# Start-up transposes of the first embedding tile: PSUM destinations and pacing between TensorE and ScalarE

A Trainium2 kernel in raw Bass, reviewed for correctness before it was run.

## The reference

~~~python
import numpy as np
import jax
import jax.numpy as jnp
def _softmax(x, axis=-1):
    return jax.nn.softmax(x, axis=axis)
def _gelu(x):
    return jax.nn.gelu(x, approximate=True)
def _silu(x):
    return jax.nn.silu(x)
def _sigmoid(x):
    return jax.nn.sigmoid(x)
def _layernorm(x, axis=-1, eps=1e-05):
    m = jnp.mean(x, axis=axis, keepdims=True)
    v = jnp.var(x, axis=axis, keepdims=True)
    return (x - m) / jnp.sqrt(v + eps)
def _scatter_add(tgt, idx, src, axis=0):
    return tgt.at[idx].add(src)
def _segment_sum(src, seg, n):
    return jax.ops.segment_sum(src, seg, n)
kernel_name = 'mk_dlrm_tower_d1_rec_r8_f91a1b'
def setup_inputs(seed: int=0):
    np.random.seed(seed)
    _w = jnp.asarray
    def _rec_inputs():
        import jax
        import jax.numpy as jnp
        _tk = jax.random.key(seed)
        dense_ctx = jax.random.normal(jax.random.fold_in(_tk, 190), (2048, 16), jnp.float32)
        ids = jnp.stack([jax.random.randint(jax.random.fold_in(_tk, 200 + f), (2048,), 0, v, jnp.int32) for f, v in enumerate([1000, 1000, 125000, 12500, 12500, 1000, 125000, 12500, 125000, 12500, 1000, 1250, 125000, 125000, 1000, 12500, 125000, 1000, 1250, 1250, 125000, 125000, 12500, 12500, 1000, 1000, 125000, 1250, 125000, 125000, 12500, 12500, 1000, 125000, 1000, 125000, 12500, 1000, 12500])], axis=1)
        tbl_0 = 0.05 * jax.random.normal(jax.random.fold_in(_tk, 500 + 0), (1000, 16), jnp.float32)
        tbl_1 = 0.05 * jax.random.normal(jax.random.fold_in(_tk, 500 + 1), (1000, 16), jnp.float32)
        tbl_2 = 0.05 * jax.random.normal(jax.random.fold_in(_tk, 500 + 2), (125000, 16), jnp.float32)
        tbl_3 = 0.05 * jax.random.normal(jax.random.fold_in(_tk, 500 + 3), (12500, 16), jnp.float32)
        tbl_4 = 0.05 * jax.random.normal(jax.random.fold_in(_tk, 500 + 4), (12500, 16), jnp.float32)
        tbl_5 = 0.05 * jax.random.normal(jax.random.fold_in(_tk, 500 + 5), (1000, 16), jnp.float32)
        tbl_6 = 0.05 * jax.random.normal(jax.random.fold_in(_tk, 500 + 6), (125000, 16), jnp.float32)
        tbl_7 = 0.05 * jax.random.normal(jax.random.fold_in(_tk, 500 + 7), (12500, 16), jnp.float32)
        tbl_8 = 0.05 * jax.random.normal(jax.random.fold_in(_tk, 500 + 8), (125000, 16), jnp.float32)
        tbl_9 = 0.05 * jax.random.normal(jax.random.fold_in(_tk, 500 + 9), (12500, 16), jnp.float32)
        tbl_10 = 0.05 * jax.random.normal(jax.random.fold_in(_tk, 500 + 10), (1000, 16), jnp.float32)
        tbl_11 = 0.05 * jax.random.normal(jax.random.fold_in(_tk, 500 + 11), (1250, 16), jnp.float32)
        tbl_12 = 0.05 * jax.random.normal(jax.random.fold_in(_tk, 500 + 12), (125000, 16), jnp.float32)
        tbl_13 = 0.05 * jax.random.normal(jax.random.fold_in(_tk, 500 + 13), (125000, 16), jnp.float32)
        tbl_14 = 0.05 * jax.random.normal(jax.random.fold_in(_tk, 500 + 14), (1000, 16), jnp.float32)
        tbl_15 = 0.05 * jax.random.normal(jax.random.fold_in(_tk, 500 + 15), (12500, 16), jnp.float32)
        tbl_16 = 0.05 * jax.random.normal(jax.random.fold_in(_tk, 500 + 16), (125000, 16), jnp.float32)
        tbl_17 = 0.05 * jax.random.normal(jax.random.fold_in(_tk, 500 + 17), (1000, 16), jnp.float32)
        tbl_18 = 0.05 * jax.random.normal(jax.random.fold_in(_tk, 500 + 18), (1250, 16), jnp.float32)
        tbl_19 = 0.05 * jax.random.normal(jax.random.fold_in(_tk, 500 + 19), (1250, 16), jnp.float32)
        tbl_20 = 0.05 * jax.random.normal(jax.random.fold_in(_tk, 500 + 20), (125000, 16), jnp.float32)
        tbl_21 = 0.05 * jax.random.normal(jax.random.fold_in(_tk, 500 + 21), (125000, 16), jnp.float32)
        tbl_22 = 0.05 * jax.random.normal(jax.random.fold_in(_tk, 500 + 22), (12500, 16), jnp.float32)
        tbl_23 = 0.05 * jax.random.normal(jax.random.fold_in(_tk, 500 + 23), (12500, 16), jnp.float32)
        tbl_24 = 0.05 * jax.random.normal(jax.random.fold_in(_tk, 500 + 24), (1000, 16), jnp.float32)
        tbl_25 = 0.05 * jax.random.normal(jax.random.fold_in(_tk, 500 + 25), (1000, 16), jnp.float32)
        tbl_26 = 0.05 * jax.random.normal(jax.random.fold_in(_tk, 500 + 26), (125000, 16), jnp.float32)
        tbl_27 = 0.05 * jax.random.normal(jax.random.fold_in(_tk, 500 + 27), (1250, 16), jnp.float32)
        tbl_28 = 0.05 * jax.random.normal(jax.random.fold_in(_tk, 500 + 28), (125000, 16), jnp.float32)
        tbl_29 = 0.05 * jax.random.normal(jax.random.fold_in(_tk, 500 + 29), (125000, 16), jnp.float32)
        tbl_30 = 0.05 * jax.random.normal(jax.random.fold_in(_tk, 500 + 30), (12500, 16), jnp.float32)
        tbl_31 = 0.05 * jax.random.normal(jax.random.fold_in(_tk, 500 + 31), (12500, 16), jnp.float32)
        tbl_32 = 0.05 * jax.random.normal(jax.random.fold_in(_tk, 500 + 32), (1000, 16), jnp.float32)
        tbl_33 = 0.05 * jax.random.normal(jax.random.fold_in(_tk, 500 + 33), (125000, 16), jnp.float32)
        tbl_34 = 0.05 * jax.random.normal(jax.random.fold_in(_tk, 500 + 34), (1000, 16), jnp.float32)
        tbl_35 = 0.05 * jax.random.normal(jax.random.fold_in(_tk, 500 + 35), (125000, 16), jnp.float32)
        tbl_36 = 0.05 * jax.random.normal(jax.random.fold_in(_tk, 500 + 36), (12500, 16), jnp.float32)
        tbl_37 = 0.05 * jax.random.normal(jax.random.fold_in(_tk, 500 + 37), (1000, 16), jnp.float32)
        tbl_38 = 0.05 * jax.random.normal(jax.random.fold_in(_tk, 500 + 38), (12500, 16), jnp.float32)
        _rk = jax.random.fold_in(_tk, 7)
        W_top1 = 0.0606339 * jax.random.normal(jax.random.fold_in(_tk, 801), (272, 512), jnp.float32)
        W_top2 = 0.0441942 * jax.random.normal(jax.random.fold_in(_tk, 802), (512, 256), jnp.float32)
        W_top3 = 0.0625 * jax.random.normal(jax.random.fold_in(_tk, 803), (256, 1), jnp.float32)
        b_top1 = jnp.zeros((512,), jnp.float32)
        b_top2 = jnp.zeros((256,), jnp.float32)
        return (dense_ctx, ids, tbl_0, tbl_1, tbl_2, tbl_3, tbl_4, tbl_5, tbl_6, tbl_7, tbl_8, tbl_9, tbl_10, tbl_11, tbl_12, tbl_13, tbl_14, tbl_15, tbl_16, tbl_17, tbl_18, tbl_19, tbl_20, tbl_21, tbl_22, tbl_23, tbl_24, tbl_25, tbl_26, tbl_27, tbl_28, tbl_29, tbl_30, tbl_31, tbl_32, tbl_33, tbl_34, tbl_35, tbl_36, tbl_37, tbl_38, W_top1, b_top1, W_top2, b_top2, W_top3)
    dense_ctx, ids, tbl_0, tbl_1, tbl_2, tbl_3, tbl_4, tbl_5, tbl_6, tbl_7, tbl_8, tbl_9, tbl_10, tbl_11, tbl_12, tbl_13, tbl_14, tbl_15, tbl_16, tbl_17, tbl_18, tbl_19, tbl_20, tbl_21, tbl_22, tbl_23, tbl_24, tbl_25, tbl_26, tbl_27, tbl_28, tbl_29, tbl_30, tbl_31, tbl_32, tbl_33, tbl_34, tbl_35, tbl_36, tbl_37, tbl_38, W_top1, b_top1, W_top2, b_top2, W_top3 = _rec_inputs()
    def _L0_rec_setup():
        import jax, jax.numpy as jnp
        import numpy as np
        NUM_FIELD = 39
        CIN_SIZE = [128, 128]
        EMBED_DIM = 16
        BATCH = 256
        key = jax.random.key(seed)
        k1, k2, k3 = jax.random.split(key, 3)
        x_emb = jax.random.normal(k1, (BATCH, NUM_FIELD, EMBED_DIM), dtype=jnp.float32)
        W0 = jax.random.normal(k2, (CIN_SIZE[0], NUM_FIELD * NUM_FIELD), dtype=jnp.float32) * 0.02
        W1 = jax.random.normal(k3, (CIN_SIZE[1], CIN_SIZE[0] * NUM_FIELD), dtype=jnp.float32) * 0.02
        return {'x_emb': x_emb, 'W0': W0, 'W1': W1}
    _L0_rec_all = _L0_rec_setup()
    _L0_rec_in = {k: v for k, v in _L0_rec_all.items() if k in ('W0', 'W1')}
    del _L0_rec_all
    return {'dense_ctx': dense_ctx, 'ids': ids, 'tbl_0': tbl_0, 'tbl_1': tbl_1, 'tbl_2': tbl_2, 'tbl_3': tbl_3, 'tbl_4': tbl_4, 'tbl_5': tbl_5, 'tbl_6': tbl_6, 'tbl_7': tbl_7, 'tbl_8': tbl_8, 'tbl_9': tbl_9, 'tbl_10': tbl_10, 'tbl_11': tbl_11, 'tbl_12': tbl_12, 'tbl_13': tbl_13, 'tbl_14': tbl_14, 'tbl_15': tbl_15, 'tbl_16': tbl_16, 'tbl_17': tbl_17, 'tbl_18': tbl_18, 'tbl_19': tbl_19, 'tbl_20': tbl_20, 'tbl_21': tbl_21, 'tbl_22': tbl_22, 'tbl_23': tbl_23, 'tbl_24': tbl_24, 'tbl_25': tbl_25, 'tbl_26': tbl_26, 'tbl_27': tbl_27, 'tbl_28': tbl_28, 'tbl_29': tbl_29, 'tbl_30': tbl_30, 'tbl_31': tbl_31, 'tbl_32': tbl_32, 'tbl_33': tbl_33, 'tbl_34': tbl_34, 'tbl_35': tbl_35, 'tbl_36': tbl_36, 'tbl_37': tbl_37, 'tbl_38': tbl_38, 'W_top1': W_top1, 'b_top1': b_top1, 'W_top2': W_top2, 'b_top2': b_top2, 'W_top3': W_top3, 'L0_rec_W0': _L0_rec_in['W0'], 'L0_rec_W1': _L0_rec_in['W1']}
def reference(dense_ctx, ids, tbl_0, tbl_1, tbl_2, tbl_3, tbl_4, tbl_5, tbl_6, tbl_7, tbl_8, tbl_9, tbl_10, tbl_11, tbl_12, tbl_13, tbl_14, tbl_15, tbl_16, tbl_17, tbl_18, tbl_19, tbl_20, tbl_21, tbl_22, tbl_23, tbl_24, tbl_25, tbl_26, tbl_27, tbl_28, tbl_29, tbl_30, tbl_31, tbl_32, tbl_33, tbl_34, tbl_35, tbl_36, tbl_37, tbl_38, W_top1, b_top1, W_top2, b_top2, W_top3, L0_rec_W0, L0_rec_W1):
    import jax
    import jax.numpy as jnp
    def _L0_rec_ref(x_emb, W0, W1):
        import jax, jax.numpy as jnp
        import numpy as np
        NUM_FIELD = 39
        CIN_SIZE = [128, 128]
        EMBED_DIM = 16
        BATCH = 256
        B, F, D = x_emb.shape
        x = x_emb
        outs = []
        for W in (W0, W1):
            last = x.shape[1]
            inter = (x[:, :, None, :] * x_emb[:, None, :, :]).reshape(B, last * F, D)
            x = jnp.einsum('bid,hi->bhd', inter, W)
            outs.append(x.sum(axis=-1))
        return jnp.concatenate(outs, axis=-1)
    e = jnp.stack([tbl_0[ids[:, 0]], tbl_1[ids[:, 1]], tbl_2[ids[:, 2]], tbl_3[ids[:, 3]], tbl_4[ids[:, 4]], tbl_5[ids[:, 5]], tbl_6[ids[:, 6]], tbl_7[ids[:, 7]], tbl_8[ids[:, 8]], tbl_9[ids[:, 9]], tbl_10[ids[:, 10]], tbl_11[ids[:, 11]], tbl_12[ids[:, 12]], tbl_13[ids[:, 13]], tbl_14[ids[:, 14]], tbl_15[ids[:, 15]], tbl_16[ids[:, 16]], tbl_17[ids[:, 17]], tbl_18[ids[:, 18]], tbl_19[ids[:, 19]], tbl_20[ids[:, 20]], tbl_21[ids[:, 21]], tbl_22[ids[:, 22]], tbl_23[ids[:, 23]], tbl_24[ids[:, 24]], tbl_25[ids[:, 25]], tbl_26[ids[:, 26]], tbl_27[ids[:, 27]], tbl_28[ids[:, 28]], tbl_29[ids[:, 29]], tbl_30[ids[:, 30]], tbl_31[ids[:, 31]], tbl_32[ids[:, 32]], tbl_33[ids[:, 33]], tbl_34[ids[:, 34]], tbl_35[ids[:, 35]], tbl_36[ids[:, 36]], tbl_37[ids[:, 37]], tbl_38[ids[:, 38]]], axis=1)
    z = _L0_rec_ref(e, L0_rec_W0, L0_rec_W1)
    z = z.reshape(z.shape[0], -1)
    h = jnp.concatenate([z, dense_ctx], axis=1)
    h = jnp.maximum(h @ W_top1 + b_top1, 0.0)
    h = jnp.maximum(h @ W_top2 + b_top2, 0.0)
    y = h @ W_top3
    return y
_drawn_inputs = setup_inputs
def setup_inputs(seed=0):
    import zlib
    import numpy as np
    out = dict(_drawn_inputs(seed))
    spreads = {'b_top1': (0.0, 0.1), 'b_top2': (0.0, 0.1)}
    factors = {'tbl_0': 8.0,
     'tbl_1': 8.0,
     'tbl_2': 8.0,
     'tbl_3': 8.0,
     'tbl_4': 8.0,
     'tbl_5': 8.0,
     'tbl_6': 8.0,
     'tbl_7': 8.0,
     'tbl_8': 8.0,
     'tbl_9': 8.0,
     'tbl_10': 8.0,
     'tbl_11': 8.0,
     'tbl_12': 8.0,
     'tbl_13': 8.0,
     'tbl_14': 8.0,
     'tbl_15': 8.0,
     'tbl_16': 8.0,
     'tbl_17': 8.0,
     'tbl_18': 8.0,
     'tbl_19': 8.0,
     'tbl_20': 8.0,
     'tbl_21': 8.0,
     'tbl_22': 8.0,
     'tbl_23': 8.0,
     'tbl_24': 8.0,
     'tbl_25': 8.0,
     'tbl_26': 8.0,
     'tbl_27': 8.0,
     'tbl_28': 8.0,
     'tbl_29': 8.0,
     'tbl_30': 8.0,
     'tbl_31': 8.0,
     'tbl_32': 8.0,
     'tbl_33': 8.0,
     'tbl_34': 8.0,
     'tbl_35': 8.0,
     'tbl_36': 8.0,
     'tbl_37': 8.0,
     'tbl_38': 8.0,
     'L0_rec_W1': 8.0}
    for name, (base, spread) in spreads.items():
        noise = np.random.default_rng([zlib.crc32(name.encode()), seed]).standard_normal(out[name].shape)
        drawn = base * np.exp(spread * noise) if base else spread * noise
        out[name] = jnp.asarray(drawn.astype(out[name].dtype))
    for name, factor in factors.items():
        out[name] = (out[name] * factor).astype(out[name].dtype)
    return out
~~~

## The kernel before

This version passed the check below.

~~~python
import numpy as np
import concourse.bass as bass
from concourse import mybir
from contextlib import ExitStack
F = 39
D = 16
B = 2048
H = 128
SHIFTS = (F + 1) // 2
PER_TILE = 3
KT = -(-SHIFTS // PER_TILE)
ROWS = PER_TILE * F
TB = 128
TILES = B // TB
CB = 32
COLS = CB * D
CPT = TB // CB
TPI = 2
CPI = CPT * TPI
NB = TB * TPI
ITERS = B // NB
Q = COLS // 128
QB = CB // Q
FO = F + 1
ET = 4
DPB = D // ET
H1, H2 = 512, 256
M1, M2 = H1 // 128, H2 // 128
ET_STEPS = ((2, 4), (2, 5), (2, 6), (3, 0))
MLP1_STEPS = ((6, 5), (6, 6), (7, 0), (7, 2), (7, 3), (7, 4))
MLP2_STEPS = ((0, 1), (0, 2), (0, 3), (0, 4))
MLP3_STEP = (0, 6)
DENSE_STEP = (4, 2)
LO_RING = 2
RING = 3
BY_DMA = 3
BY_PE = KT - BY_DMA
REPS = BY_PE
CYCLE = ROWS + KT
REP_BANKS = 2
GAP = 32
ITEMS_AT = ((3,), (4,), (5,), (), (6,), (), ())
LAYER1 = ((0, 2, 1, 1, 1, 1, 1), (1, 1, 1, 1, 0, 0, 0), *3 * ((2, 1, 1, 1, 1, 1, 1),), (1, 1, 1, 1, 0, 0, 0))
def after(engine, semaphore, value):
    if isinstance(value, int) and value <= 0:
        return
    engine.wait_ge(semaphore, value)
def held_in_slot(c, k):
    return 2 if c == 0 and k < 2 else RING
def rows_of(k):
    return sum(k + n * KT < SHIFTS for n in range(PER_TILE)) * F
def fields_at(c, k):
    if not 1 <= c <= len(LAYER1):
        return range(0)
    first = sum(map(sum, LAYER1[:c - 1])) + sum(LAYER1[c - 1][:k])
    return range(first, first + LAYER1[c - 1][k])
def rep_bank(c, item):
    return (c * REPS + item) % REP_BANKS
def rep_before(c, item):
    bank, back = rep_bank(c, item), 0
    while True:
        item -= 1
        if item < 0:
            item, c, back = REPS - 1, (c - 1) % CPI, back + 1
        if rep_bank(c, item) == bank:
            return back, item
def chunk_after(it, c):
    return (it, c + 1) if c + 1 < CPI else (it + 1, 0)
def chunk_before(it, c):
    return (it, c - 1) if c else (it - 1, CPI - 1)
def cin_tower(nc, dense_t, ids, tables, w_top1, b_top1, w_top2, b_top2, w_top3, w0, w1,
              select, identity, e_scratch, out):
    f32, f32r, i32 = mybir.dt.float32, mybir.dt.float32r, mybir.dt.int32
    ALU = mybir.AluOpType
    ACT = mybir.ActivationFunctionType
    ctx = ExitStack()
    with ctx:
        def sb(name, shape, dt=f32):
            return ctx.enter_context(nc.sbuf_tensor(name, shape, dt))
        def ps(name, shape, dt=f32):
            return ctx.enter_context(nc.psum_tensor(name, shape, dt))
        def sem(name):
            return ctx.enter_context(nc.semaphore(name))
        SELECTED = CYCLE
        select_r = sb("select_r", [2 * FO, SELECTED], f32r)
        ident = sb("ident", [128, 128])
        w0_hi = sb("w0_hi", [ROWS, KT, H], f32r)
        w0_lo = sb("w0_lo", [ROWS, KT, H], f32r)
        w1T = sb("w1T", [H, F, H])
        wt1_cin = sb("wt1_cin", [128, 2, H1])
        wt1_dense = sb("wt1_dense", [3 * GAP, H1], f32r)
        wt2 = sb("wt2", [128, M1, H2])
        wt3 = sb("wt3", [128, M2])
        bias1 = sb("bias1", [128, M1])
        bias2 = sb("bias2", [128, M2])
        ids_sb = [sb(f"ids_sb{n}", [128, F], i32) for n in range(2)]
        e_rows = [sb(f"e_rows{n}", [128, F * D]) for n in range(2)]
        e_parts = sb("e_parts", [128, D, 2, FO])
        eT = [sb(f"eT{n}", [2 * FO, TB, D], f32r) for n in range(2)]
        cycle = [sb(f"cycle{n}", [CYCLE, COLS]) for n in range(2)]
        left = [sb(f"left{n}", [ROWS, COLS]) for n in range(2)]
        shifted = sb("shifted", [ROWS, BY_DMA, COLS])
        products = sb("products", [ROWS, RING, COLS])
        product_hi = sb("product_hi", [ROWS, RING, COLS], f32r)
        product_lo = sb("product_lo", [ROWS, LO_RING, COLS], f32r)
        x1 = sb("x1", [H, COLS])
        x1T_hi = sb("x1T_hi", [128, Q, H], f32r)
        x1T_lo = sb("x1T_lo", [128, Q, H], f32r)
        e_diag = [sb(f"e_diag{n}", [128, QB, Q, 2, FO], f32r) for n in range(2)]
        G = sb("G", [H, FO, 2 * NB])
        staging = G[:, :, :].rearrange("p f b -> p (f b)")
        w0_both = staging[0:ROWS, 0:2 * KT * H].rearrange("p (a k h) -> p a k h", a=2, k=KT)
        w0_sum = w0_both[:, 0, :, :]
        wt1_dense_f = staging[0:3 * GAP, 2 * KT * H + SELECTED:2 * KT * H + SELECTED + H1]
        select_f = staging[0:2 * FO, 2 * KT * H:2 * KT * H + SELECTED]
        dense_parts = sb("dense_parts", [3 * GAP, NB], f32r)
        h1 = sb("h1", [128, M1, NB])
        h2 = sb("h2", [128, M2, NB])
        z2 = h2[:, 1, :]
        dense_now = h2[0:3 * GAP, 0, :]
        y = h2[0:1, 1, :]
        rep_ps = [ps(f"rep_ps{n}", [128, COLS]) for n in range(REP_BANKS)]
        x1_ps = [ps(f"x1_ps{n}", [H, COLS]) for n in range(2)]
        aux_ps = ps("aux_ps", [128, 512])
        g_ps = [ps(f"g_ps{n}", [128, QB * FO]) for n in range(2)]
        mlp_ps = ps("mlp_ps", [128, 2, NB])
        consts_loaded = sem("consts_loaded")
        w0_loaded = sem("w0_loaded")
        w1_loaded = sem("w1_loaded")
        dense_loaded = sem("dense_loaded")
        dense_hi_ready = sem("dense_hi_ready")
        dense_split = sem("dense_split")
        zeroed = sem("zeroed")
        wt1_dense_loaded = sem("wt1_dense_loaded")
        wt1_dense_split = sem("wt1_dense_split")
        mlp_loaded = sem("mlp_loaded")
        select_ready = sem("select_ready")
        w0_step = sem("w0_step")
        w0_split = sem("w0_split")
        ids_loaded = [sem(f"ids_loaded{n}") for n in range(2)]
        gathered = [sem(f"gathered{n}") for n in range(2)]
        tiles_begun = sem("tiles_begun")
        e_hi_ready = sem("e_hi_ready")
        split_done = sem("split_done")
        eT_in_ps = sem("eT_in_ps")
        eT_ready = sem("eT_ready")
        cycle_in_ps = sem("cycle_in_ps")
        cycle_ready = sem("cycle_ready")
        left_ready = sem("left_ready")
        rep_in_ps = sem("rep_in_ps")
        shifted_ready = [sem(f"shifted_ready{n}") for n in range(BY_DMA)]
        product_ready = sem("product_ready")
        hi_ready = sem("hi_ready")
        lo_ready = sem("lo_ready")
        contracted = sem("contracted")
        x1_ready = sem("x1_ready")
        e_stored = sem("e_stored")
        e_diag_ready = [sem(f"e_diag_ready{n}") for n in range(2)]
        x1T_in_ps = sem("x1T_in_ps")
        x1T_hi_ready = sem("x1T_hi_ready")
        x1T_lo_ready = sem("x1T_lo_ready")
        g_in_ps = sem("g_in_ps")
        e_diag_free = sem("e_diag_free")
        g_ready = sem("g_ready")
        z2_in_ps = sem("z2_in_ps")
        z2_ready = sem("z2_ready")
        h1_in_ps = sem("h1_in_ps")
        h1_ready = sem("h1_ready")
        h2_in_ps = sem("h2_in_ps")
        h2_ready = sem("h2_ready")
        y_in_ps = sem("y_in_ps")
        y_ready = sem("y_ready")
        y_stored = sem("y_stored")
        block = ctx.enter_context(nc.Block())
        @block.sync
        def _(sp):
            for slot in range(TPI):
                sp.dma_start(ids_sb[slot][:, :], ids[slot * TB:(slot + 1) * TB, :]).then_inc(ids_loaded[slot], 16)
            sp.dma_start(ident[:, :], identity).then_inc(consts_loaded, 16)
            sp.dma_start(select_f, select).then_inc(consts_loaded, 16)
            sp.dma_start(w0_both, w0).then_inc(w0_loaded, 16)
            sp.wait_ge(zeroed, 1)
            for n in range(3):
                sp.dma_start(wt1_dense_f[n * GAP:n * GAP + D, :], w_top1[2 * H:2 * H + D, :]).then_inc(wt1_dense_loaded, 16)
            sp.dma_start(w1T[:, :, :], w1).then_inc(w1_loaded, 16)
            sp.dma_start(wt1_cin[:, :, :], w_top1[0:2 * H, :].rearrange("(k p) n -> p k n", p=128)).then_inc(mlp_loaded, 16)
            sp.dma_start(wt2[:, :, :], w_top2.rearrange("(k p) n -> p k n", p=128)).then_inc(mlp_loaded, 16)
            sp.dma_start(wt3[:, :], w_top3).then_inc(mlp_loaded, 16)
            sp.dma_start(bias1[:, :], b_top1).then_inc(mlp_loaded, 16)
            sp.dma_start(bias2[:, :], b_top2).then_inc(mlp_loaded, 16)
            def store_parts(t, first_row):
                sp.wait_ge(split_done, t + 1)
                sp.dma_start(e_scratch[bass.ds(first_row, TB), :, :], e_parts[:, :, :, :].rearrange("b d q f -> b d (q f)")).then_inc(e_stored, 16)
            def spread(it, c):
                g = it * CPI + c
                if isinstance(it, int) and g == 0:
                    sp.wait_ge(e_stored, 16)
                sp.wait_ge(e_diag_free, g + 1)
                rows = e_scratch[bass.ds(it * NB + c * CB, CB), :, :].rearrange("(q b) d x -> b d q x", b=QB)
                for b in range(QB):
                    sp.dma_start(e_diag[c % 2][b * D:(b + 1) * D, b, :, :, :].rearrange("p q a f -> p q (a f)").bitcast(f32),
                                 rows[b]).then_inc(e_diag_ready[c % 2], 16)
            def rotate(it, c):
                sp.wait_ge(cycle_ready, it * CPI + c + 1)
                for n in range(PER_TILE):
                    start = -n * KT % F
                    sp.dma_start(left[c % 2][n * F:(n + 1) * F, :], cycle[c % 2][start:start + F, :]).then_inc(left_ready, 16)
            def shift_rows(it, c):
                after(sp, product_ready, (it * CPI + c) * KT)
                for k in range(BY_PE, KT):
                    rows = rows_of(k)
                    sp.dma_start(shifted[0:rows, k - BY_PE, :], cycle[c % 2][k:k + rows, :]).then_inc(shifted_ready[k - BY_PE], 16)
            def load_dense(it):
                after(sp, dense_split, it)
                for n in range(3 * GAP // D):
                    sp.dma_start(dense_now[n * D:(n + 1) * D, :], dense_t[:, bass.ds(it * NB, NB)]).then_inc(dense_loaded, 16)
            def store_y(it):
                sp.wait_ge(y_ready, it + 1)
                sp.dma_start(out.rearrange("b o -> o b")[:, bass.ds(it * NB, NB)], y[:, :]).then_inc(y_stored, 16)
            def body(it, first=False, second=False, final=False):
                for c in range(CPI):
                    has_next = not (final and c == CPI - 1)
                    if has_next:
                        rotate(*chunk_after(it, c))
                    spread(it, c)
                    if has_next:
                        shift_rows(*chunk_after(it, c))
                    if c % CPT == 2 and not (final and c >= CPT):
                        store_parts(it * TPI + c // CPT + 1, it * NB + (c // CPT + 1) * TB)
                    if c == 0 and not first and not second:
                        store_y(it - 2)
                    if c == 2 and not first:
                        load_dense(it - 1)
                    if c % CPT == 0 and not final:
                        slot = c // CPT
                        sp.wait_ge(gathered[slot], (it + 1) * (16 * F))
                        sp.dma_start(ids_sb[slot][:, :], ids[bass.ds((it + 1) * NB + slot * TB, TB), :]).then_inc(ids_loaded[slot], 16)
            store_parts(0, 0)
            rotate(0, 0)
            shift_rows(0, 0)
            body(0, first=True)
            body(1, second=True)
            with sp.Fori(2, ITERS - 1) as it:
                body(it)
            body(ITERS - 1, final=True)
            store_y(ITERS - 2)
            load_dense(ITERS - 1)
            store_y(ITERS - 1)
            sp.wait_ge(y_stored, 16 * ITERS)
        @block.gpsimd
        def _(pool):
            def body(it):
                for slot in range(TPI):
                    pool.wait_ge(ids_loaded[slot], it * 16 + 16)
                    after(pool, split_done, (it - 1) * TPI + slot + 1)
                    pool.sem_inc(tiles_begun, 1)
                    for f in range(F):
                        nc.gpsimd.indirect_dma_start(
                            out=e_rows[slot][:, f * D:(f + 1) * D], out_offset=None, in_=tables[f],
                            in_offset=bass.IndirectOffsetOnAxis(ap=ids_sb[slot][:, f:f + 1], axis=0),
                        ).then_inc(gathered[slot], 16)
            body(0)
            with pool.Fori(1, ITERS) as it:
                body(it)
        @block.tensor
        def _(pe):
            def columns(c):
                return eT[c // CPT][:, :, :].rearrange("r b d -> r (b d)")[:, c % CPT * COLS:(c % CPT + 1) * COLS]
            def transpose_e(t, n):
                pe.wait_ge(split_done, t + 1)
                after(pe, eT_ready, t * ET + n)
                for m in range(DPB):
                    last = nc.tensor.transpose(aux_ps[0:2 * FO, m * TB:(m + 1) * TB],
                                               e_parts[:, n * DPB + m, :, :].rearrange("b q f -> b (q f)"), ident[:, :])
                last.then_inc(eT_in_ps, 1)
            def replicate(it, c, item):
                g = it * CPI + c
                if item == 0 and c % CPT == 0:
                    pe.wait_ge(eT_ready, (it * TPI + c // CPT + 1) * ET)
                back, before = rep_before(c, item)
                if before == 0:
                    after(pe, cycle_ready, g - back + 1)
                else:
                    after(pe, product_ready, (g - back) * KT + before + 1)
                rows = rows_of(item) if item else CYCLE
                nc.tensor.matmul(rep_ps[rep_bank(c, item)][0:rows, :], select_r[:, item:item + rows], columns(c),
                                 start=True, stop=True).then_inc(rep_in_ps if item else cycle_in_ps, 1)
            def contract(it, c, k):
                g = it * CPI + c
                if k == 0:
                    after(pe, x1_ready, g - 1)
                pe.wait_ge(hi_ready, g * KT + k + 1)
                rows, slot = rows_of(k), (c * KT + k) % RING
                nc.tensor.matmul(x1_ps[c % 2][:, :], w0_hi[0:rows, k, :], product_hi[0:rows, slot, :], start=(k == 0), stop=False)
                nc.tensor.matmul(x1_ps[c % 2][:, :], w0_lo[0:rows, k, :], product_hi[0:rows, slot, :], start=False, stop=False)
                pe.wait_ge(lo_ready, g * KT + k + 1)
                last = nc.tensor.matmul(x1_ps[c % 2][:, :], w0_hi[0:rows, k, :], product_lo[0:rows, (c * KT + k) % LO_RING, :],
                                        start=False, stop=(k == KT - 1))
                last.then_inc(contracted, 1)
            def transpose_x1(it, c, final=False):
                g = it * CPI + c
                pe.wait_ge(x1_ready, g + 1)
                after(pe, x1T_lo_ready, g)
                if (c % CPT, 0) == (2, 0) and not final:
                    pe.wait_ge(eT_ready, (it * TPI + c // CPT + 2) * ET)
                for q in range(Q):
                    last = nc.tensor.transpose(aux_ps[:, q * 128:(q + 1) * 128], x1[:, q * 128:(q + 1) * 128], ident[:, :])
                last.then_inc(x1T_in_ps, 1)
            def make_g(it, c, q, final=False):
                g = it * CPI + c
                if q == 0:
                    pe.wait_ge(x1T_hi_ready, g + 1)
                    pe.wait_ge(x1T_lo_ready, g + 1)
                    pe.wait_ge(e_diag_ready[c % 2], (it * (CPI // 2) + c // 2 + 1) * (16 * QB))
                after(pe, g_ready, Q * g + q - 1)
                if q == Q - 1 and c % CPT == 2 and not final:
                    pe.wait_ge(e_stored, (it * TPI + c // CPT + 2) * 16)
                for n, (x, part) in enumerate(((x1T_hi, 0), (x1T_hi, 1), (x1T_lo, 0))):
                    last = nc.tensor.matmul(g_ps[q % 2][:, :], x[:, q, :], e_diag[c % 2][:, :, q, part, :],
                                            start=(n == 0), stop=(n == 2))
                last.then_inc(e_diag_free if q == Q - 1 else g_in_ps, 1)
            def layer1(it, fields):
                for j in fields:
                    if j == 0:
                        pe.wait_ge(g_ready, Q * CPI * (it + 1))
                        after(pe, y_ready, it)
                    last = nc.tensor.matmul(mlp_ps[:, 0, :], w1T[:, j, :], G[:, j, bass.ds(it % 2 * NB, NB)],
                                            start=(j == 0), stop=(j == F - 1))
                    if j == F - 1:
                        last.then_inc(z2_in_ps, 1)
            def mlp1(it, third):
                if third == 0:
                    pe.wait_ge(z2_ready, it + 1)
                    pe.wait_ge(dense_split, it + 1)
                if third == 3:
                    pe.wait_ge(h1_ready, it * M1 + 2)
                operands = ((wt1_cin[:, 0, :], G[:, F, bass.ds(it % 2 * NB, NB)]), (wt1_dense[:, :], dense_parts[:, :]),
                            (wt1_cin[:, 1, :], z2[:, :]))
                for n in (2 * third, 2 * third + 1):
                    m, part = n // 3, n % 3
                    weights, x = operands[part]
                    last = nc.tensor.matmul(mlp_ps[:, m % 2, :], weights[:, m * 128:(m + 1) * 128], x,
                                            start=(part == 0), stop=(part == 2))
                if third % 3 == 2:
                    last.then_inc(h1_in_ps, 1)
            def mlp2(it, quarter):
                if quarter == 0:
                    pe.wait_ge(h1_ready, (it + 1) * M1)
                for n in (2 * quarter, 2 * quarter + 1):
                    m, k = n // M1, n % M1
                    last = nc.tensor.matmul(mlp_ps[:, m, :], wt2[:, k, m * 128:(m + 1) * 128], h1[:, k, :],
                                            start=(k == 0), stop=(k == M1 - 1))
                if quarter == 3:
                    last.then_inc(h2_in_ps, 1)
            def mlp3(it):
                pe.wait_ge(h2_ready, (it + 1) * M2)
                for k in range(M2):
                    last = nc.tensor.matmul(mlp_ps[0:1, 0, :], wt3[:, k:k + 1], h2[:, k, :], start=(k == 0), stop=(k == M2 - 1))
                last.then_inc(y_in_ps, 1)
            def chunk(it, c, first=False, second=False, final=False):
                has_last = not (first and c == 0)
                has_next = not (final and c == CPI - 1)
                next_tile = it * TPI + c // CPT + 1
                makes_eT = not (final and c >= CPT)
                last = chunk_before(it, c)
                for k in range(KT):
                    for item in ITEMS_AT[k]:
                        if item < REPS:
                            replicate(it, c, item)
                        elif has_next:
                            replicate(*chunk_after(it, c), item - REPS)
                    if makes_eT and (c % CPT, k) in ET_STEPS:
                        if (c % CPT, k) == ET_STEPS[0]:
                            after(pe, x1T_lo_ready, it * CPI + c)
                        transpose_e(next_tile, ET_STEPS.index((c % CPT, k)))
                    if has_last:
                        if k == 1:
                            transpose_x1(*last, final and c >= CPT)
                        if k >= KT - Q:
                            make_g(*last, k - (KT - Q), final and c >= CPT)
                    if not first:
                        layer1(it - 1, fields_at(c, k))
                        if (c, k) in MLP1_STEPS:
                            mlp1(it - 1, MLP1_STEPS.index((c, k)))
                    if not first and not second:
                        if (c, k) in MLP2_STEPS:
                            mlp2(it - 2, MLP2_STEPS.index((c, k)))
                        if (c, k) == MLP3_STEP:
                            mlp3(it - 2)
                    contract(it, c, k)
            pe.wait_ge(consts_loaded, 32)
            for n in range(ET):
                transpose_e(0, n)
            pe.wait_ge(select_ready, 1)
            pe.wait_ge(w0_split, 2)
            for item in range(ITEMS_AT[0][0]):
                replicate(0, 0, item)
            for c in range(CPI):
                chunk(0, c, first=True)
            pe.wait_ge(w1_loaded, 16)
            pe.wait_ge(wt1_dense_split, 2)
            pe.wait_ge(mlp_loaded, 5 * 16)
            for c in range(CPI):
                chunk(1, c, second=True)
            with pe.Fori(2, ITERS - 1) as it:
                for c in range(CPI):
                    chunk(it, c)
            end = ITERS - 1
            for c in range(CPI):
                chunk(end, c, final=True)
            for n in range(len(MLP2_STEPS)):
                mlp2(end - 1, n)
            transpose_x1(end, CPI - 1)
            mlp3(end - 1)
            for q in range(Q):
                make_g(end, CPI - 1, q)
            layer1(end, range(F))
            for n in range(len(MLP1_STEPS)):
                mlp1(end, n)
            for n in range(len(MLP2_STEPS)):
                mlp2(end, n)
            mlp3(end)
        @block.scalar
        def _(act):
            def copy_eT(slot, t, n):
                act.wait_ge(eT_in_ps, t * ET + n + 1)
                nc.scalar.copy(eT[slot][:, :, n * DPB:(n + 1) * DPB].rearrange("r b d -> r d b"),
                               aux_ps[0:2 * FO, :].rearrange("r (d b) -> r d b", b=TB)).then_inc(eT_ready, 1)
            def copy_cycle(it, c):
                g = it * CPI + c
                act.wait_ge(cycle_in_ps, g + 1)
                nc.scalar.copy(cycle[c % 2][:, :], rep_ps[rep_bank(c, 0)][0:CYCLE, :]).then_inc(cycle_ready, 1)
            def round_product(it, c, k):
                g = it * CPI + c
                act.wait_ge(product_ready, g * KT + k + 1)
                after(act, contracted, g * KT + k + 1 - held_in_slot(c, k))
                n, rows = c * KT + k, rows_of(k)
                nc.scalar.copy(product_hi[0:rows, n % RING, :], products[0:rows, n % RING, :]).then_inc(hi_ready, 1)
            def copy_x1(it, c):
                act.wait_ge(contracted, (it * CPI + c + 1) * KT)
                nc.scalar.copy(x1[:, :], x1_ps[c % 2][:, :]).then_inc(x1_ready, 1)
            def round_x1T(it, c):
                act.wait_ge(x1T_in_ps, it * CPI + c + 1)
                nc.scalar.copy(x1T_hi[:, :, :].rearrange("p q i -> p (q i)"), aux_ps[:, :]).then_inc(x1T_hi_ready, 1)
            def copy_g(it, c, q):
                if q == Q - 1:
                    act.wait_ge(e_diag_free, it * CPI + c + 3)
                else:
                    act.wait_ge(g_in_ps, (it * CPI + c) * (Q - 1) + q + 1)
                nc.scalar.copy(G[:, :, bass.ds(it % 2 * NB + c * CB + q * QB, QB)].rearrange("i f b -> i b f"),
                               g_ps[q % 2][:, :].rearrange("i (b f) -> i b f", f=FO)).then_inc(g_ready, 1)
            def copy_z2(it):
                after(act, y_stored, 16 * it)
                act.wait_ge(z2_in_ps, it + 1)
                nc.scalar.copy(z2[:, :], mlp_ps[:, 0, :]).then_inc(z2_ready, 1)
            def round_dense(it):
                act.wait_ge(dense_loaded, (it + 1) * (16 * 3 * GAP // D))
                nc.scalar.copy(dense_parts[:, :], dense_now[:, :]).then_inc(dense_hi_ready, 1)
            def relu1(it, pair):
                act.wait_ge(h1_in_ps, it * 2 + pair + 1)
                for m in (2 * pair, 2 * pair + 1):
                    nc.scalar.activation(h1[:, m, :], mlp_ps[:, m % 2, :], ACT.Relu, bias=bias1[:, m:m + 1]).then_inc(h1_ready, 1)
            def relu2(it):
                act.wait_ge(h2_in_ps, it + 1)
                for m in range(M2):
                    nc.scalar.activation(h2[:, m, :], mlp_ps[:, m, :], ACT.Relu, bias=bias2[:, m:m + 1]).then_inc(h2_ready, 1)
            def copy_y(it):
                act.wait_ge(y_in_ps, it + 1)
                nc.scalar.copy(y[:, :], mlp_ps[0:1, 0, :]).then_inc(y_ready, 1)
            def chunk(it, c, first=False, second=False, final=False):
                has_last = not (first and c == 0)
                has_next = not (final and c == CPI - 1)
                next_tile = it * TPI + c // CPT + 1
                makes_eT = not (final and c >= CPT)
                last = chunk_before(it, c)
                for k in range(KT):
                    if k + 1 < KT:
                        round_product(it, c, k + 1)
                    elif has_next:
                        round_product(*chunk_after(it, c), 0)
                    if k == 0 and has_last:
                        copy_x1(*last)
                    if REPS in ITEMS_AT[k] and has_next:
                        copy_cycle(*chunk_after(it, c))
                    c1, k1 = (c, k - 1) if k else (c - 1, KT - 1)
                    if makes_eT and (c % CPT, k) in ET_STEPS:
                        copy_eT((c // CPT + 1) % TPI, next_tile, ET_STEPS.index((c % CPT, k)))
                    if k > KT - Q and has_last:
                        copy_g(*last, k1 - (KT - Q))
                    if k == 0 and not (first and c <= 1):
                        copy_g(*chunk_before(*last), Q - 1)
                    if not first and c1 >= 0:
                        if len(fields_at(c1, k1)) and fields_at(c1, k1)[-1] == F - 1:
                            copy_z2(it - 1)
                        if (c1, k1) in MLP1_STEPS[2::3]:
                            relu1(it - 1, MLP1_STEPS[2::3].index((c1, k1)))
                    if not first and not second and (c1, k1) == MLP2_STEPS[-1]:
                        relu2(it - 2)
                    if k == 1 and has_last:
                        round_x1T(*last)
                    if (c, k) == DENSE_STEP and not first:
                        round_dense(it - 1)
                    if (c, k) == MLP3_STEP and not first and not second:
                        copy_y(it - 2)
            for n in range(ET):
                copy_eT(0, 0, n)
            act.wait_ge(mlp_loaded, 5 * 16)
            copy_cycle(0, 0)
            round_product(0, 0, 0)
            for c in range(CPI):
                chunk(0, c, first=True)
            for c in range(CPI):
                chunk(1, c, second=True)
            with act.Fori(2, ITERS - 1) as it:
                for c in range(CPI):
                    chunk(it, c)
            end = ITERS - 1
            for c in range(CPI):
                chunk(end, c, final=True)
            copy_x1(end, CPI - 1)
            copy_g(end, CPI - 2, Q - 1)
            relu2(end - 1)
            round_x1T(end, CPI - 1)
            copy_y(end - 1)
            for q in range(Q):
                copy_g(end, CPI - 1, q)
            round_dense(end)
            copy_z2(end)
            for pair in range(M1 // 2):
                relu1(end, pair)
            relu2(end)
            copy_y(end)
        @block.vector
        def _(dve):
            nc.vector.memset(wt1_dense_f, 0.0).then_inc(zeroed, 1)
            dve.wait_ge(consts_loaded, 32)
            nc.vector.tensor_copy(select_r[:, :], select_f).then_inc(select_ready, 1)
            for n in range(2):
                nc.vector.memset(e_diag[n][:, :, :, :, :].bitcast(f32), 0.0).then_inc(e_diag_free, 1)
            nc.vector.memset(e_parts[:, :, 0, F], 1.0)
            nc.vector.memset(e_parts[:, :, 1, F], 0.0)
            dve.wait_ge(w0_loaded, 16)
            nc.vector.memset(w0_both[0:F, 1, 0, :], 0.0).then_inc(w0_step, 1)
            dve.wait_ge(w0_step, 1)
            nc.vector.tensor_tensor(w0_sum, w0_sum, w0_both[:, 1, :, :], ALU.add).then_inc(w0_step, 1)
            dve.wait_ge(w0_step, 2)
            nc.vector.tensor_copy(w0_hi[:, :, :], w0_sum).then_inc(w0_split, 1)
            dve.wait_ge(w0_split, 1)
            nc.vector.tensor_tensor(w0_lo[:, :, :], w0_sum, w0_hi[:, :, :].bitcast(f32), ALU.subtract).then_inc(w0_split, 1)
            dve.wait_ge(wt1_dense_loaded, 48)
            nc.vector.tensor_copy(wt1_dense[:, :], wt1_dense_f).then_inc(wt1_dense_split, 1)
            dve.wait_ge(wt1_dense_split, 1)
            nc.vector.tensor_tensor(wt1_dense[2 * GAP:3 * GAP, :], wt1_dense_f[2 * GAP:3 * GAP, :],
                                    wt1_dense[2 * GAP:3 * GAP, :].bitcast(f32), ALU.subtract).then_inc(wt1_dense_split, 1)
            def split_hi(t, it, slot):
                dve.wait_ge(gathered[slot], (it + 1) * (16 * F))
                after(dve, eT_in_ps, ET * t)
                after(dve, e_stored, 16 * t)
                nc.vector.tensor_copy(e_parts[:, :, 0, 0:F].bitcast(f32r),
                                      e_rows[slot][:, :].rearrange("b (f d) -> b d f", d=D)).then_inc(e_hi_ready, 1)
            def split_lo(t, slot):
                dve.wait_ge(e_hi_ready, t + 1)
                nc.vector.tensor_tensor(e_parts[:, :, 1, 0:F], e_rows[slot][:, :].rearrange("b (f d) -> b d f", d=D),
                                        e_parts[:, :, 0, 0:F], ALU.subtract).then_inc(split_done, 1)
            def multiply(it, c, k):
                g = it * CPI + c
                n, rows = c * KT + k, rows_of(k)
                if k == 0:
                    dve.wait_ge(left_ready, (g + 1) * (16 * PER_TILE))
                    x = cycle[c % 2]
                elif k < BY_PE:
                    dve.wait_ge(rep_in_ps, g * (BY_PE - 1) + k)
                    x = rep_ps[rep_bank(c, k)]
                else:
                    dve.wait_ge(shifted_ready[k - BY_PE], (g + 1) * 16)
                    x = shifted[:, k - BY_PE, :]
                after(dve, lo_ready, g * KT + k + 1 - held_in_slot(c, k))
                nc.vector.tensor_tensor(products[0:rows, n % RING, :], x[0:rows, :],
                                        left[c % 2][0:rows, :], ALU.mult).then_inc(product_ready, 1)
            def lower_part(it, c, k):
                g = it * CPI + c
                n, rows = c * KT + k, rows_of(k)
                dve.wait_ge(hi_ready, g * KT + k + 1)
                after(dve, contracted, g * KT + k + 1 - LO_RING)
                nc.vector.tensor_tensor(product_lo[0:rows, n % LO_RING, :], products[0:rows, n % RING, :],
                                        product_hi[0:rows, n % RING, :].bitcast(f32), ALU.subtract).then_inc(lo_ready, 1)
            def lower_dense(it):
                dve.wait_ge(dense_hi_ready, it + 1)
                nc.vector.tensor_tensor(dense_parts[GAP:2 * GAP, :], dense_now[GAP:2 * GAP, :],
                                        dense_parts[GAP:2 * GAP, :].bitcast(f32), ALU.subtract).then_inc(dense_split, 1)
            def lower_x1T(it, c):
                dve.wait_ge(x1T_hi_ready, it * CPI + c + 1)
                nc.vector.tensor_tensor(x1T_lo[:, :, :].rearrange("p q i -> p (q i)"), aux_ps[:, :],
                                        x1T_hi[:, :, :].rearrange("p q i -> p (q i)").bitcast(f32),
                                        ALU.subtract).then_inc(x1T_lo_ready, 1)
            def chunk(it, c, first=False, final=False):
                has_last = not (first and c == 0)
                has_next = not (final and c == CPI - 1)
                last = chunk_before(it, c)
                for k in range(KT):
                    if k + 1 < KT:
                        multiply(it, c, k + 1)
                    elif has_next:
                        multiply(*chunk_after(it, c), 0)
                    lower_part(it, c, k)
                    if k == 2 and has_last:
                        lower_x1T(*last)
                    if (c, k - 2) == DENSE_STEP and not first:
                        lower_dense(it - 1)
                    if c == 2 and k == 1:
                        split_hi(it * TPI + 1, it, 1)
                    if c == 2 and k == 2:
                        split_lo(it * TPI + 1, 1)
                    if c == CPT + 2 and k == 1 and not final:
                        split_hi(it * TPI + 2, it + 1, 0)
                    if c == CPT + 2 and k == 2 and not final:
                        split_lo(it * TPI + 2, 0)
            split_hi(0, 0, 0)
            split_lo(0, 0)
            multiply(0, 0, 0)
            for c in range(CPI):
                chunk(0, c, first=True)
            with dve.Fori(1, ITERS - 1) as it:
                for c in range(CPI):
                    chunk(it, c)
            end = ITERS - 1
            for c in range(CPI):
                chunk(end, c, final=True)
            lower_x1T(end, CPI - 1)
            lower_dense(end)
_INS = ["dense_ctx", "ids"] + [f"tbl_{f}" for f in range(F)] + [
    "W_top1", "b_top1", "W_top2", "b_top2", "W_top3", "L0_rec_W0", "L0_rec_W1"]
def _constants():
    copies = np.zeros((2, FO, CYCLE), np.float32)
    copies[:, np.arange(CYCLE) % F, np.arange(CYCLE)] = 1.0
    return {"select": copies.reshape(2 * FO, -1), "identity": np.eye(128, dtype=np.float32)}
def kernel(**inputs):
    import concourse.bacc as _bacc
    from concourse.bass_utils import run_bass_kernel_spmd as _run
    nc = _bacc.Bacc("TRN2", target_bir_lowering=False, num_devices=1)
    arrays, aps = {}, {}
    given = {name: np.ascontiguousarray(inputs[name]) for name in _INS}
    given.update(_constants())
    w0 = given["L0_rec_W0"].reshape(H, F, F)
    tile, row = np.divmod(np.arange(KT * ROWS), ROWS)
    block, field = np.divmod(row, F)
    j, k = (field - block * KT) % F, (field + tile) % F
    both = np.stack([w0[:, j, k], w0[:, k, j]])
    given["L0_rec_W0"] = np.ascontiguousarray(both.reshape(2, H, KT, ROWS).transpose(3, 0, 2, 1))
    given["L0_rec_W1"] = np.ascontiguousarray(given["L0_rec_W1"].reshape(H, H, F).transpose(1, 2, 0))
    given["dense_ctx"] = np.ascontiguousarray(given["dense_ctx"].T)
    for name in ("b_top1", "b_top2", "W_top3"):
        given[name] = np.ascontiguousarray(given[name].reshape(-1, 128).T)
    for name, a in given.items():
        arrays[f"in_{name}_dram"] = a
        aps[name] = nc.dram_tensor(f"in_{name}_dram", a.shape, mybir.dt.from_np(a.dtype), kind="ExternalInput").ap()
    out = nc.dram_tensor("out_0_dram", (B, 1), mybir.dt.float32, kind="ExternalOutput").ap()
    e_scratch = nc.dram_tensor("e_scratch", (B, D, 2 * FO), mybir.dt.float32, kind="Internal").ap()
    cin_tower(nc, aps["dense_ctx"], aps["ids"], [aps[f"tbl_{f}"] for f in range(F)], aps["W_top1"], aps["b_top1"],
              aps["W_top2"], aps["b_top2"], aps["W_top3"], aps["L0_rec_W0"], aps["L0_rec_W1"],
              aps["select"], aps["identity"], e_scratch, out)
    r = _run(nc, [arrays], core_ids=[0])
    return r.results[0]["out_0_dram"]
~~~

## The change

Before the main loop, the first tile's embeddings are transposed in four groups, and each group had to wait until ScalarE had copied the previous one out of `aux_ps`. Three more PSUM banks (`x1_ps[0]`, `x1_ps[1]`, `mlp_ps`) are idle at that point. The change therefore gives each of the four groups its own bank through `first_ps`, and TensorE issues all four without waiting. Later tiles still go through `aux_ps` with the same `eT_ready` wait as before.

~~~diff
--- before.py
+++ after.py
@@ -123,8 +123,9 @@
         x1_ps = [ps(f"x1_ps{n}", [H, COLS]) for n in range(2)]
         aux_ps = ps("aux_ps", [128, 512])
         g_ps = [ps(f"g_ps{n}", [128, QB * FO]) for n in range(2)]
         mlp_ps = ps("mlp_ps", [128, 2, NB])
+        first_ps = [aux_ps[:, :], x1_ps[0][:, :], x1_ps[1][:, :], mlp_ps[:, :, :].rearrange("p m b -> p (m b)")]
         consts_loaded = sem("consts_loaded")
         w0_loaded = sem("w0_loaded")
         w1_loaded = sem("w1_loaded")
         dense_loaded = sem("dense_loaded")
@@ -265,13 +266,14 @@
         @block.tensor
         def _(pe):
             def columns(c):
                 return eT[c // CPT][:, :, :].rearrange("r b d -> r (b d)")[:, c % CPT * COLS:(c % CPT + 1) * COLS]
-            def transpose_e(t, n):
+            def transpose_e(t, n, bank):
                 pe.wait_ge(split_done, t + 1)
-                after(pe, eT_ready, t * ET + n)
+                if not isinstance(t, int) or t > 0:
+                    pe.wait_ge(eT_ready, t * ET + n)
                 for m in range(DPB):
-                    last = nc.tensor.transpose(aux_ps[0:2 * FO, m * TB:(m + 1) * TB],
+                    last = nc.tensor.transpose(bank[0:2 * FO, m * TB:(m + 1) * TB],
                                                e_parts[:, n * DPB + m, :, :].rearrange("b q f -> b (q f)"), ident[:, :])
                 last.then_inc(eT_in_ps, 1)
             def replicate(it, c, item):
                 g = it * CPI + c
@@ -371,9 +373,9 @@
                             replicate(*chunk_after(it, c), item - REPS)
                     if makes_eT and (c % CPT, k) in ET_STEPS:
                         if (c % CPT, k) == ET_STEPS[0]:
                             after(pe, x1T_lo_ready, it * CPI + c)
-                        transpose_e(next_tile, ET_STEPS.index((c % CPT, k)))
+                        transpose_e(next_tile, ET_STEPS.index((c % CPT, k)), aux_ps)
                     if has_last:
                         if k == 1:
                             transpose_x1(*last, final and c >= CPT)
                         if k >= KT - Q:
@@ -389,9 +391,9 @@
                             mlp3(it - 2)
                     contract(it, c, k)
             pe.wait_ge(consts_loaded, 32)
             for n in range(ET):
-                transpose_e(0, n)
+                transpose_e(0, n, first_ps[n])
             pe.wait_ge(select_ready, 1)
             pe.wait_ge(w0_split, 2)
             for item in range(ITEMS_AT[0][0]):
                 replicate(0, 0, item)
@@ -421,12 +423,12 @@
                 mlp2(end, n)
             mlp3(end)
         @block.scalar
         def _(act):
-            def copy_eT(slot, t, n):
+            def copy_eT(slot, t, n, bank):
                 act.wait_ge(eT_in_ps, t * ET + n + 1)
                 nc.scalar.copy(eT[slot][:, :, n * DPB:(n + 1) * DPB].rearrange("r b d -> r d b"),
-                               aux_ps[0:2 * FO, :].rearrange("r (d b) -> r d b", b=TB)).then_inc(eT_ready, 1)
+                               bank[0:2 * FO, :].rearrange("r (d b) -> r d b", b=TB)).then_inc(eT_ready, 1)
             def copy_cycle(it, c):
                 g = it * CPI + c
                 act.wait_ge(cycle_in_ps, g + 1)
                 nc.scalar.copy(cycle[c % 2][:, :], rep_ps[rep_bank(c, 0)][0:CYCLE, :]).then_inc(cycle_ready, 1)
@@ -483,9 +485,9 @@
                     if REPS in ITEMS_AT[k] and has_next:
                         copy_cycle(*chunk_after(it, c))
                     c1, k1 = (c, k - 1) if k else (c - 1, KT - 1)
                     if makes_eT and (c % CPT, k) in ET_STEPS:
-                        copy_eT((c // CPT + 1) % TPI, next_tile, ET_STEPS.index((c % CPT, k)))
+                        copy_eT((c // CPT + 1) % TPI, next_tile, ET_STEPS.index((c % CPT, k)), aux_ps)
                     if k > KT - Q and has_last:
                         copy_g(*last, k1 - (KT - Q))
                     if k == 0 and not (first and c <= 1):
                         copy_g(*chunk_before(*last), Q - 1)
@@ -502,9 +504,9 @@
                         round_dense(it - 1)
                     if (c, k) == MLP3_STEP and not first and not second:
                         copy_y(it - 2)
             for n in range(ET):
-                copy_eT(0, 0, n)
+                copy_eT(0, 0, n, first_ps[n])
             act.wait_ge(mlp_loaded, 5 * 16)
             copy_cycle(0, 0)
             round_product(0, 0, 0)
             for c in range(CPI):
~~~

## The check

The check is the build for the chip, then a run in the instruction-level simulator with its race detector on. The run must end, and the outputs must be finite and agree with the reference within bounds. The ways it can end:

A. it passes
B. a data race: two accesses to the same memory (SBUF, PSUM or DRAM) that nothing orders, a PSUM bank conflict among them
C. a semaphore race: a wait that different increments can meet, or an increment or clear that is not ordered with a wait and can change what the wait sees
D. deadlock or hang: instructions wait on each other for ever, whether the build finds the cycle, the simulator stops, or the run times out
E. NaN or inf turns up in an output or on the way
F. wrong values: finite, but they differ from the reference by more than the check allows
G. a read of memory that was never written or still holds another tile's data, or an access out of bounds
H. the build refuses the kernel: no space, an operand or instruction that the hardware rules do not allow, or a check of the builder such as low-precision accumulation
I. the chip stops the program with an error

## The review, before the run

The risk is that three banks with later owners gain an early writer (TensorE) and an early reader (ScalarE), while three waits disappear.

**Dropped waits.** For `t == 0` the old code waited for `eT_ready` at 1, 2 and 3, which protected the single bank `aux_ps`. Group n now writes only `first_ps[n]`, and the four entries are distinct tensors. While ScalarE copies group n, TensorE writes another bank. The Trainium skill's PSUM page says collisions are per bank and quadrant, so this overlap is legal if the four tensors lie in four banks.

**Bank count.** `rep_ps` takes 2 banks, `x1_ps` 2 and `aux_ps` 1. `g_ps` takes 2, since two outputs of 320 fp32 cannot share a bank of 512. `mlp_ps` is 2 × 256 fp32 = 2 KiB, one bank. The total is 8, and the four destinations are four whole banks.

**Reuse of `x1_ps[0]` and `x1_ps[1]`.** The next writers are `contract(0, 0, 0)` and `contract(0, 1, 0)`. Their own guard `after(pe, x1_ready, g - 1)` is skipped at g = 0 and g = 1, so it gives no protection here. The protection is earlier: `replicate(0, 0, 0)` has `item == 0 and c % CPT == 0`, so it runs `pe.wait_ge(eT_ready, ... * ET)` with value 4. `ITEMS_AT[0][0]` is 3, so item 0 is issued in the prologue, ahead of every contract. Value 4 means all four ScalarE copies are done. This is the place that deserves the least trust, and it holds.

**Reuse of `mlp_ps`.** The next writer is `layer1(0, ...)` in iteration 1, long after the same wait. Its first matmul has `start=(j == 0)`, so written-bits left by the transposes do not matter. Contract's k = 0 matmul starts its group the same way and writes all 128 partitions. Partitions 80–127, which the transposes leave untouched, are never read first.

**Reuse of `aux_ps`.** The next writer is `transpose_x1(0, 0)` in chunk 1, after `eT_ready >= 4`. Then `transpose_e(1, 0, aux_ps)` waits for 1·4 + 0 = 4, and its `x1T_lo_ready` guard is unchanged.

**Semaphore counts.** `eT_in_ps` still rises by 4 per tile, all from TensorE. The skill's TensorE page states that matmuls complete in program order, so value n + 1 identifies group n even when TensorE runs ahead. ScalarE waits for 1, 2, 3, 4. `split_hi` for tile 1 waits for 4 before overwriting `e_parts`. `eT_ready` has one incrementing engine and the same totals. No new cycle appears: ScalarE's copies need only `eT_in_ps`, and TensorE then waits for 4.

**Condition for later tiles.** `if not isinstance(t, int) or t > 0` keeps the wait for every later tile in the peeled iterations and for every loop expression. Only t = 0 drops it.

**Call sites.** Each function has two calls, prologue and chunk. All four pass a bank, and both prologues use the same `first_ps[n]`, so the ScalarE source matches the TensorE destination.

**Shapes.** Each group is four [80, 128] outputs at columns m·128, covering [80, 512]; the copy reads exactly that region. The `mlp_ps` view merges contiguous dimensions, as `G` does for `staging`, and slicing a rearranged view is already done there and in `columns`. Output dtype stays fp32.

**Sources.** `e_parts` is complete at `split_done >= 1`, and `ident` at `consts_loaded >= 32`. Both waits remain.

**Numerics.** The arithmetic and data are identical.

Remaining doubt: a builder or detector rule about views of these PSUM tensors, or an ordering that the dropped waits supplied elsewhere. No access depending on `eT_ready` 1–3 was found.

A 95%, B 2%, C 0.5%, D 0.5%, E 0.3%, F 0.5%, G 0.4%, H 0.6%, I 0.2%.

Forecast: A.

## The result

The version passed the check.

## Why

The change takes three waits out of the start-up and gives three PSUM banks an early use. It holds because one later wait covers every bank it borrows.

**No destination is shared.** Group n is written to `first_ps[n]` and copied out of `first_ps[n]`. The four entries are `aux_ps`, `x1_ps[0]`, `x1_ps[1]` and `mlp_ps`, each 128 partitions by 512 fp32, which is one 2 KiB bank. TensorE can fill one while ScalarE reads another, so the old waits at 1, 2 and 3 have nothing left to protect. If one bank were listed twice, the second group could overwrite the first before its copy.

**The hand-back goes through one wait.** The first matmuls into `x1_ps[0]` and `x1_ps[1]` are at g = 0 and g = 1. There `after(pe, x1_ready, g - 1)` has a value of at most 0 and returns without waiting. The first wait that orders them is in `replicate(0, 0, 0)`: `pe.wait_ge(eT_ready, (it * TPI + c // CPT + 1) * ET)`, with value (0 + 0 + 1) · 4 = 4.

`ITEMS_AT[0][0]` is 3, so item 0 is issued in the prologue, before any `contract`. TensorE therefore writes neither bank again until all four copies are done. The same wait precedes `layer1`, the next writer of `mlp_ps`, and `transpose_x1(0, 0)`, the next writer of `aux_ps`. Had this wait been for three copies, both `x1_ps` copies would still have been done, but `replicate` could have read `eT[0]` before the last copy filled it. `contract` is also held by `pe.wait_ge(hi_ready, g * KT + k + 1)`, which at g = 0 needs `round_product(0, 0, 0)`, and ScalarE's program places that after all four copies.

**Later tiles keep their pacing.** They still share `aux_ps`. The condition `if not isinstance(t, int) or t > 0:` skips only t = 0. Tile 1 waits for 1 · 4 + n, and a loop expression always takes the wait. Dropping it for every tile would have let group n + 1 overwrite group n in `aux_ps`.

**The counts still identify the groups.** `eT_in_ps` rises once per group and ScalarE waits for 1, 2, 3, 4. TensorE may now run ahead, but the Trainium skill's TensorE page says matmuls complete in issue order, so value n + 1 still means group n has landed. For tile 1, `after(dve, eT_in_ps, ET * t)` still holds back `split_hi` until all four groups have read `e_parts`.

**Leftovers in the borrowed banks do no harm.** `contract` begins with `start=(k == 0)` and covers 128 partitions by 512 columns. `layer1` begins with `start=(j == 0)`, and `mlp1` and `mlp2` also start their groups explicitly. Neither the transposed data nor the written-bits are carried into a sum.

**The shapes fit.** Four outputs of 80 by 128 fill columns 0 to 511, which the copy reads. `g_ps` would not have served: it has 8 · 40 = 320 columns, and the third output ends at 384.

The evidence is one pass of the check. It does not show which bank each tensor was given, and it shows no timing, so any gain at start-up is not measured. None of the slips named here was run.

## On a chip

The check counts a PSUM bank conflict among the races it looks for, and it reported none. No chip was run, so it was not observed there that ScalarE's reads and TensorE's writes during start-up never meet in one bank and quadrant, which the Trainium skill's PSUM page says ends in a collision error. The sizes in the code make four separate banks the natural placement, but no chip run and no printed allocation is shown.

## The review in hindsight

The forecast was right. The deciding step was to see that contract's own guard "is skipped at g = 0 and g = 1, so it gives no protection here", and then to find a wait that does protect: `replicate(0, 0, 0)` at value 4, in the prologue ahead of every contract. The review did not mention that contract's `hi_ready` wait also comes after the copies in ScalarE's program. Stopping at the skipped guard would have suggested a race; never reaching it would have left a pass unproved.

The review also checked that `t == 0` alone loses its wait and that both prologues index the same list.

One small gap is in the bank count. It reasons that two `g_ps` tensors cannot share a bank and totals eight, but the placement of `mlp_ps`, allocated after them, is inferred from sizes rather than read from a line. The result gives no sign of trouble there.

## What to carry to other kernels

When a change borrows an idle buffer for start-up work, find the next writer of that buffer and the wait that orders it after the last borrowed read. The owner's own guard may be skipped on its first trips, so evaluate it with the real trip number and then look for another wait on the same engine ahead of that write. When a wait is dropped for a special first case, check that the condition keeps it for peeled trips and for loop expressions. Check also that the borrowed buffer is large enough and that its next accumulation starts afresh.
